# A change to a kernel

A Trainium2 kernel in raw Bass. Each change is traced through the code before it is run; then its result is given, and at the end why.

## The inputs

From the reference program:

~~~python
kernel_name = 'mk_rec_standalone_d1_rec_r8_24cf80'
~~~

The reference program's inputs, by name, type and shape:

~~~text
r_target_item: int32 [256, 2]
r_hist_item: int32 [256, 200, 2]
r_neg_hist_item: int32 [256, 200, 2]
r_hist_valid_lens: int32 [256]
r_sparse_feature: int32 [256, 8]
L0_rec_dense_feature: float32 [256, 16]
L0_rec_emb: float32 [12500, 32]
L0_rec_gru_wih: float32 [192, 64]
L0_rec_gru_whh: float32 [192, 64]
L0_rec_gru_bih: float32 [192]
L0_rec_gru_bhh: float32 [192]
L0_rec_augru_wih: float32 [192, 64]
L0_rec_augru_whh: float32 [192, 64]
L0_rec_augru_bih: float32 [192]
L0_rec_augru_bhh: float32 [192]
L0_rec_att_w1: float32 [256, 64]
L0_rec_att_b1: float32 [64]
L0_rec_att_w2: float32 [64, 16]
L0_rec_att_b2: float32 [16]
L0_rec_att_w3: float32 [16, 1]
L0_rec_att_b3: float32 [1]
L0_rec_bn_gamma: float32 [336]
L0_rec_bn_beta: float32 [336]
L0_rec_dnn_w1: float32 [336, 256]
L0_rec_dnn_b1: float32 [256]
L0_rec_dnn_w2: float32 [256, 128]
L0_rec_dnn_b2: float32 [128]
L0_rec_out_w: float32 [128, 1]
L0_rec_out_b: float32 [1]
~~~

## The kernel

This version passes the check below. Parts that the changes do not touch are left out, as marked.

~~~python
from contextlib import ExitStack
from itertools import count
from dataclasses import dataclass, replace
import concourse.bass as bass
from concourse import mybir
F32 = mybir.dt.float32
BF16 = mybir.dt.bfloat16
I32 = mybir.dt.int32
U32 = mybir.dt.uint32
ALU = mybir.AluOpType
ACT = mybir.ActivationFunctionType
AX = mybir.AxisListType
B, T, E, V = 256, 200, 32, 12500
D = 2 * E
HALF = D
P = 128
NSP = 8
ND = 16
HID1, HID2 = 256, 128
ATT1, ATT2 = 64, 16
BN_EPS = 1e-5
MASKED = 1e9
NG = 4
S = B // NG
UN = 8
BODIES = T // UN
MISC = 2 + NSP + 1
IDX = 2 * T
RING = 32
RB = UN * P
UNITS = 64
TABLE = 4 * 56
ROWS = T + 4 * P
R_, Z_, N_, HN_ = 0, 1, 2, 3
GG, AA, AG = 0, 1, 2
@dataclass(frozen=True)
class Phase:
    modes: tuple
    aug: bool
    att: int
    query: int
    att_before: int
    query_before: int
    first: tuple = ()
    second: tuple = ()
    reset: tuple = ()
    soft: int = -1
    clock: bool = False
    @property
    def width(self):
        return S * len(self.modes)
    @property
    def parts(self):
        if len(self.modes) == 2 and self.modes[0] == self.modes[1]:
            return ((self.modes[0], 0, 2 * S),)
        return tuple((m, k * S, S) for k, m in enumerate(self.modes))
ALONE = Phase((GG,), False, S, 0, S, 0, first=("x1",), second=("x2",), clock=True)
ALONE_FIRST = replace(ALONE, second=("x22",))
ALONE_RESET = replace(ALONE, reset=((1, 0),))
ALONE_LAST = replace(ALONE, first=("x3",))
SOFT_1 = Phase((GG, GG), False, 2 * S, 0, S, 0, first=("x3",), reset=((0, 0),), soft=0)
MIX_2 = Phase((AG, AG), True, 2 * S, 0, 2 * S, 0, first=("x3",), second=("x22",))
MIX_2_LAST = replace(MIX_2, second=())
SOFT_2 = Phase((AG, AG), True, 2 * S, 2, 2 * S, 0, first=("x3", "x4"), reset=((0, 1), (1, 0)), soft=1)
MIX_3 = Phase((AG, AG), True, 2 * S, 2, 2 * S, 2, first=("x3",), second=("x4",))
SOFT_3 = Phase((AG, AG), True, 2 * S, 2, 2 * S, 2, first=("x4",), reset=((1, 1),), soft=2)
MIX_4 = Phase((AG, AA), True, 2 * S, 2, 2 * S, 2, first=("x4",))
SOFT_4 = Phase((AG, AA), True, 0, 2, 2 * S, 2, reset=((1, 0),), soft=3)
REST = Phase((AA, AA), True, 0, 0, 0, 0)
def build_dien(nc, lens_row, lens_col, ints, dense, emb, gate_w, gate_b, att_w1, att_b1, att_w2, att_b2,
               att_w3, att_b3, bn_par, w1, b1, w2, b2, out_w, out_b, out):
    ctx = ExitStack()
    with ctx:
        def sb(name, shape, dt=F32):
            return ctx.enter_context(nc.sbuf_tensor(name, shape, dt))
        def bank(name):
            return ctx.enter_context(nc.psum_tensor(name, [P, 512], F32))
        def sem(name):
            return ctx.enter_context(nc.semaphore(name))
        ring = sb("ring", [P, RING * UN, P])
# ... lines 81 to 86 left out
        def early(shape, dt=F32):
            n = 1
            for k in shape:
                n *= k
            flat = ringf[:, spare[0]:spare[0] + n]
            spare[0] += n
            assert spare[0] <= RING * RB
            flat = flat if dt == F32 else flat.bitcast(dt)
            return flat if len(shape) == 1 else flat.rearrange("p (a b) -> p a b", a=shape[0])
# ... lines 96 to 111 left out
        perm_t = sb("perm_t", [P, 2, B])
# ... lines 113 to 115 left out
        gw = sb("gw", [P, 18, P])
        minus_r = sb("minus_r", [P, 3, P])
# ... lines 118 to 139 left out
        r_t = sb("r_t", [P, P])
        z_t = sb("z_t", [P, P])
# ... lines 142 to 145 left out
        keep_t = sb("keep_t", [P, P])
# ... lines 147 to 150 left out
        feat = [late[:, 0, :], late[:, 1, :], sb("feat2", [P, B])[:, :]]
        fnorm = [late[:, 2 + k, :] for k in range(3)]
        par = sb("par", [P, 3, 2])
        stats = sb("stats", [P, 3, 6])
        mv = sb("mv", [P, 3, 2])
        std = sb("std", [P, 3])
        sc = sb("sc", [P, 3])
        w1_sb = sb("w1_sb", [P, 3, HID1])
        b1_sb = sb("b1_sb", [P, 2])
        w2_sb = sb("w2_sb", [P, 2, HID2])
        b2_sb = sb("b2_sb", [P, 1])
        ow_sb = sb("ow_sb", [P, 1])
        ob_sb = sb("ob_sb", [1, 1])
        h1 = late[:, 5:7, :]
        h2 = late[:, 7, :]
        ycol = sb("ycol", [P, 2])
        yrow = late[0:1, 0, :]
        bank_r = [bank(f"bank_r{q}") for q in range(2)]
        bank_z = bank("bank_z")
        bank_n = [bank(f"bank_n{q}") for q in range(2)]
        turn_bank = bank("turn_bank")
        bank_1 = bank("bank_1")
        bank_2 = bank("bank_2")
        sort_bank = [bank_r[0], bank_r[1], bank_n[0], bank_n[1]]
        att_dram = nc.dram_tensor("att_dram", [NG, ROWS, S], F32, kind="Internal").ap()
        s_lens = sem("s_lens")
        s_raw = sem("s_raw")
        s_weights = sem("s_weights")
        s_dnn = sem("s_dnn")
        s_consts = sem("s_consts")
        s_dve = sem("s_dve")
        s_perm = sem("s_perm")
        s_plain = sem("s_plain")
        s_sorted = sem("s_sorted")
        s_bounds = sem("s_bounds")
        s_table = sem("s_table")
# ... lines 187 to 190 left out
        s_pair = [sem(f"s_pair{f}") for f in range(8)]
        s_turned = {k: sem(f"s_turned_{k}") for k in ("x1", "x2", "x3", "x4")}
        s_filed = {k: sem(f"s_filed_{k}") for k in ("x1", "x2", "x3", "x4")}
        s_target = sem("s_target")
        s_sparse = sem("s_sparse")
# ... lines 196 to 206 left out
        s_a1 = sem("s_a1")
# ... lines 208 to 227 left out
        s_h1c = sem("s_h1c")
        s_h2 = sem("s_h2")
        s_h2c = sem("s_h2c")
# ... lines 231 to 236 left out
        r_mm = sem("r_mm")
        z_mm = sem("z_mm")
        n_mm = sem("n_mm")
        r_ok = sem("r_ok")
        z_ok = sem("z_ok")
# ... lines 242 to 247 left out
        def limited(value, low, high):
            return value if isinstance(value, int) else value.with_bounds(min_val=low, max_val=high)
# ... lines 250 to 267 left out
            def loop(phase, low, high):
                with eng.Fori(0, high - low) as i:
                    one(phase, eng.snap(limited(low + i, 0, 4 * BODIES)))
# ... lines 271 to 284 left out
        def since(eng, plan, phase, body, g):
            known = {(SOFT_1, 0): 0, (SOFT_2, 1): 0, (SOFT_3, 2): 0, (SOFT_4, 3): 0}.get((phase, g))
            if known is not None:
                return known
            return larger(eng, f"since{g}", body - plan.e[g], 1, 1, 4 * BODIES)
        def bias(mode, g):
            return bias_col[:, 4 * mode + g:4 * mode + g + 1]
        def slot_of(eng, name, body):
            if isinstance(body, int):
                return body % RING * RB
            return held(eng, name, (body & (RING - 1)) * RB, 0, (RING - 1) * RB)
        def ticks(slot, tick, n, width):
            flat = ringf[:, bass.ds(limited(slot + tick * P, 0, (RING * UN - n) * P), n * P)]
            return flat if width == P else flat.rearrange("p (t c) -> p t c", c=P)[:, :, 0:width]
        gru_at = [(0, 0), (1, 0), (1, 1), (1, 0)]
        aug_at = [(0, 0), (0, 1), (1, 1), (1, 0)]
        def scores_of(eng, g, plan):
            k = (0, 1, 2, 1)[g]
            start = [0, plan.s2, plan.e[0], plan.e[1] + 1][g]
            first = UN if g == 0 else held(eng, "scores_at", start * UN + UN, UN, 52 * UN)
            return k, first
        block = ctx.enter_context(nc.Block())
        @block.sync
        def _(sp):
            sp.dma_start(lrow_i, lens_row).then_inc(s_lens, 16)
            sp.dma_start(lcol_i[:, :], lens_col).then_inc(s_lens, 16)
            sp.dma_start(raw[:, :, :], ints[:, :, 0:IDX + MISC]).then_inc(s_raw, 16)
            sp.dma_start(gw[:, 0:12, :], gate_w).then_inc(s_weights, 16)
            sp.dma_start(gw[0:D, 12:18, :], gate_w[0:D, 6:12, :]).then_inc(s_weights, 16)
            sp.dma_start(gw[D:P, 12:18, :], gate_w[D:P, 0:6, :]).then_inc(s_weights, 16)
            sp.dma_start(gb_col[:, 0:12], gate_b).then_inc(s_weights, 16)
            sp.dma_start(gb_col[0:D, 12:18], gate_b[0:D, 6:12]).then_inc(s_weights, 16)
# ... lines 317 to 324 left out
            sp.dma_start(par[:, :, :], bn_par).then_inc(s_dnn, 16)
            sp.dma_start(w1_sb[:, :, :], w1).then_inc(s_dnn, 16)
            sp.dma_start(b1_sb[:, :], b1).then_inc(s_dnn, 16)
            sp.dma_start(w2_sb[:, :, :], w2).then_inc(s_dnn, 16)
            sp.dma_start(b2_sb[:, :], b2).then_inc(s_dnn, 16)
            sp.dma_start(ow_sb[:, :], out_w).then_inc(s_dnn, 16)
            sp.dma_start(ob_sb[:, :], out_b).then_inc(s_dnn, 16)
# ... lines 332 to 339 left out
            def save_att(g):
                sp.wait_ge(s_ptc, g + 1)
                sp.dma_start(att_dram[g, 0:P, :], prob_t[:, 0, :]).then_inc(s_pd[g], 16)
                sp.dma_start(att_dram[g, P:T, :], prob_t[0:T - P, 1, :]).then_inc(s_pd[g], 16)
                sp.wait_ge(s_pd[g], 32)
            def rows_of(g, nxt):
                return held(sp, f"first{g}", (nxt - plan.e[g] - 1) * UN, 0, ROWS - UN)
            def load_att(g, first, at, landed):
                half, blk = aug_at[g]
                src = att_dram[g, bass.ds(first, UN), :].rearrange("(a t) d -> a t d", a=1)
                sp.dma_start(mult[half * D:(half + 1) * D, bass.ds(at, UN), blk * S:(blk + 1) * S],
                             src.to_broadcast([D, UN, S])).then_inc(landed, 16)
            def interest_slots(groups, body):
                return [slot_of(sp, f"keep{g}", body + plan.e[g] + 1 - starts[g]) for g in groups]
            def keep_interests(groups, slots, low, landed):
                for g, slot in zip(groups, slots):
                    half, blk = gru_at[g]
                    to_half, to_blk = aug_at[g]
                    dst = ringf[to_half * D:(to_half + 1) * D, bass.ds(slot, RB)].rearrange("p (t c) -> p t c", c=P)
                    sp.dma_start(dst[:, low:low + 4, to_blk * S:(to_blk + 1) * S],
                                 state[half * D:(half + 1) * D, low:low + 4, blk * S:(blk + 1) * S]).then_inc(landed, 16)
# ... lines 361 to 364 left out
            e = plan.e
            def one(phase, body, nxt=None):
                base = body * UN if isinstance(body, int) else sp.snap(body * UN)
                at, firsts, loads = None, [], 0
# ... lines 369 to 401 left out
        def _(pool):
            nc.gpsimd.iota(iota_b, pattern=[[1, B]], base=0, channel_multiplier=0,
                           allow_small_or_imprecise_dtypes=True).then_inc(s_consts, 1)
            nc.gpsimd.iota(iota_p[:, :], pattern=[[1, 1]], base=0, channel_multiplier=1,
                           allow_small_or_imprecise_dtypes=True).then_inc(s_consts, 1)
            nc.gpsimd.iota(pos2, pattern=[[S, NG], [0, 2], [1, S]], base=0, channel_multiplier=0,
                           allow_small_or_imprecise_dtypes=True).then_inc(s_consts, 1)
            nc.gpsimd.memset(ident[:, :], 0.0).then_inc(s_consts, 1)
            pool.wait_ge(s_consts, 4)
            nc.gpsimd.affine_select(out=ident[:, :], in_=ident[:, :], compare_op=ALU.not_equal, fill=1.0, base=0,
                                    pattern=[[-1, P]], channel_multiplier=1).then_inc(s_consts, 1)
            nc.gpsimd.iota(slot_no[:, :], pattern=[[1, T]], base=0, channel_multiplier=0,
                           allow_small_or_imprecise_dtypes=True).then_inc(s_consts, 1)
            def gather(dst, idx):
                return nc.gpsimd.indirect_dma_start(
                    out=dst, out_offset=None, in_=emb[:, :],
                    in_offset=bass.IndirectOffsetOnAxis(ap=idx, axis=0))
            def stage(f, g, unit, use):
                if not (isinstance(use, int) and use == 1):
                    pool.wait_ge(s_pair[f], (use - 1) * 64)
                at = limited(unit * 4, 0, TABLE - 4)
                nc.gpsimd.tensor_copy(stage_idx[:, f, :], table[:, g, bass.ds(at, 4)]).then_inc(s_stage[f], 1)
            def fetch(f):
                for k in range(2):
                    for i in range(2):
                        gather(fetched[:, f, k, i * E:(i + 1) * E],
                               stage_idx[:, f, 2 * k + i:2 * k + i + 1]).then_inc(s_pair[f], 16)
# ... lines 429 to 470 left out
            entry = (ALONE_LAST, SOFT_3)
            def one(phase, body, nxt=None):
                seq = sequence(phase, body)
                if not seq:
# ... lines 475 to 491 left out
            for c in range(2):
                for f in range(NSP):
                    gather(sparse[:, c, f * E:(f + 1) * E], misc_idx[:, c, 2 + f:3 + f]).then_inc(s_sparse, 16)
        @block.tensor
        def _(pe):
            mm = nc.tensor.matmul
            pe.wait_ge(s_perm, 1)
            for g in range(NG):
                for k in range(2):
                    last = mm(sort_bank[g][:, 0:IDX + MISC], perm2[:, k, g * P:(g + 1) * P], rows[:, k, :],
                              start=k == 0, stop=k == 1)
                last.then_inc(s_sorted, 1)
            pe.wait_ge(s_consts, 6)
            pe.wait_ge(s_plain, 1)
            for c in range(2):
                for k in range(2):
                    last = nc.tensor.transpose(bank_z[:, (2 * c + k) * P:(2 * c + k + 1) * P],
                                               perm[:, k, c * P:(c + 1) * P], ident[:, :])
            last.then_inc(s_permt, 1)
            pe.wait_ge(s_dnn, 128)
            for k in range(2):
                last = mm(bank_2[0:ND, 0:B], dense_sb[:, k, :], perm[:, k, :], start=k == 0, stop=k == 1)
            last.then_inc(s_dt, 1)
            def turn(keys, second, body, n0, n1):
                at = 2 * P if second else 0
                for key in keys:
                    use, units = use_of(key, body, n0, n1)
                    for f, landed in units:
                        pe.wait_ge(s_pair[f], landed * 64)
                        pair = fetched[:, f, :, :].rearrange("p k d -> p (k d)")
                        last = nc.tensor.transpose(turn_bank[:, at:at + P], pair, ident[:, :])
                        at += P
                    last.then_inc(s_turned[key[0:2]], 1)
            def use_of(key, body, n0, n1):
                if key == "x1":
                    return body + 2, ((0, body + 2), (1, body + 2))
                if key == "x2":
                    return body + 1, ((2, body + 1),)
                if key == "x22":
                    if isinstance(body, int):
                        return 1, ((2, 1), (3, 1))
                    return body, ((2, body), (3, n0 + 1))
                if key == "x3":
                    return n0 + 2, ((4, n0 + 2), (5, n0 + 2))
                return n1 + 1, ((6, n1 + 1), (7, n1 + 1))
            def seed(to, phase, g, x_of, first):
                for n, (mode, at, width) in enumerate(phase.parts):
                    out_ = to[:, 0:2 * phase.width]
                    if width < phase.width:
                        out_ = out_.rearrange("p (t c) -> p t c", t=2)[:, :, at:at + width]
                    x = x_of(phase.width)
                    if width < phase.width:
                        x = x.rearrange("p (t c) -> p t c", t=2)[:, :, at:at + width]
                    mm(out_, gw[:, 6 * mode + g, :], x, start=first and n == 0, stop=True, skip_group_check=True)
            def add_state(to, off, phase, u, w_of, h):
                for mode, at, width in phase.parts:
                    lo = off + u % 2 * phase.width + at
                    last = mm(to[:, lo:lo + width], w_of(mode), h[:, at:at + width], start=False, stop=True,
                              skip_group_check=True)
                return last
            def pair_of_states(p, width):
                two = state[:, 2 * p:2 * p + 2, :]
                return two.rearrange("p t c -> p (t c)") if width == P else two[:, :, 0:width]
            def att_layer1(p, width, m):
                pe.wait_ge(s_qh, m)
                pe.wait_ge(s_a1, m)
                mm(bank_1[:, 0:2 * width], aw1[:, 1, :], pair_of_states(p, width), start=True, stop=False)
                mm(bank_1[:, 0:2 * width], aw1[:, 3, :], qh[:, p % 2, 0:2 * width], start=False,
                   stop=True).then_inc(s_l1, 1)
            def att_layer2(p, width, m):
                pe.wait_ge(s_a1, m + 1)
                mm(bank_2[:, 0:2 * width], aw2[:, p, :], att1[:, 0:2 * width], start=p == 0, stop=p == 3,
                   skip_group_check=True).then_inc(s_l2, 1)
            def att_layer3(width, body1):
                pe.wait_ge(s_a2, body1)
                for k in range(2 * width // P):
                    last = mm(bank_2[:, 4 * S + 8 * k:4 * S + 8 * (k + 1)], att2[:, k * P:(k + 1) * P], aw3[:, :],
                              start=k == 0, stop=True, skip_group_check=True)
                last.then_inc(s_l3, 1)
            def att_turn(g):
                pe.wait_ge(s_prob, g + 1)
                nc.tensor.transpose(turn_bank[:, 0:S], prob[:, 0:P], ident[0:S, 0:S])
                nc.tensor.transpose(turn_bank[0:T - P, S:2 * S], prob[:, P:T], ident[0:S, 0:S]).then_inc(s_pt, 1)
            def keep_clock(bank_, n):
                for _ in range(n):
                    mm(bank_[:, 0:2 * P], ident[:, :], gw[:, 0:2, :], start=True, stop=True, skip_group_check=True)
            pe.wait_ge(s_setup, 1)
            keep_clock(bank_1, 8)
            pe.wait_ge(s_permc, 1)
            for f in (0, 1):
                pe.wait_ge(s_pair[f], 64)
                last = nc.tensor.transpose(turn_bank[:, f * P:(f + 1) * P],
                                           fetched[:, f, :, :].rearrange("p k d -> p (k d)"), ident[:, :])
            last.then_inc(s_turned["x1"], 1)
            pe.wait_ge(s_filed["x1"], 2)
            for to, g in ((bank_r[0], R_), (bank_z, Z_), (bank_n[0], N_)):
                seed(to, ALONE, g, lambda width: ticks(0, 0, 2, width), True)
            pe.wait_ge(s_target, 64)
            nc.tensor.transpose(bank_1[:, 0:P], target[:, :, :].rearrange("p c d -> p (c d)"),
                                ident[:, :]).then_inc(s_query, 1)
            pe.wait_ge(s_qcopy, 5)
            mm(bank_2[:, 0:4 * S], aw1[:, 0, :], query[:, :, :].rearrange("p k d -> p (k d)"), start=True,
               stop=True).then_inc(s_hq, 1)
            pe.wait_ge(s_hqs, 1)
            plan = Plan(pe)
            e = plan.e
            def filed_before(phase, body, n0, n1):
                if phase in (ALONE, ALONE_RESET, ALONE_LAST):
                    pe.wait_ge(s_filed["x2"], body * 2 + 2)
                if phase is SOFT_1:
                    pe.wait_ge(s_filed["x2"], body * 2 + 2)
                if phase in (MIX_2, MIX_2_LAST):
                    pe.wait_ge(s_filed["x2"], body * 2 + n0 * 2 - 2)
                if phase in (MIX_3, SOFT_3):
                    pe.wait_ge(s_filed["x4"], n1 * 2)
            def first_filed(phase, body, n0, n1):
                for key in phase.first:
                    pe.wait_ge(s_filed[key], use_of(key, body, n0, n1)[0] * 2)
            copied = {MIX_2: 1, MIX_2_LAST: 1, MIX_3: 2, SOFT_3: 2, MIX_4: 3}
            def one(phase, body, nxt=None):
                nxt = nxt or phase
                base = body * UN if isinstance(body, int) else pe.snap(body * UN)
                here, then = slot_of(pe, "here", body), slot_of(pe, "then", body + 1)
                sets = phase.first + phase.second
                n0 = n1 = None
                if "x3" in sets or phase in (MIX_2, MIX_2_LAST):
                    n0 = -1 if phase is ALONE_LAST else since(pe, plan, phase, body, 0)
                if "x4" in sets:
                    n1 = since(pe, plan, phase, body, 1)
                for u in range(UN):
                    q, t1 = u // 2 % 2, base + (u + 1)
                    w = phase.width
                    if u == 0:
                        filed_before(phase, body, n0, n1)
                    if u == 5 and phase.soft >= 0:
                        first_filed(phase, body, n0, n1)
                        if phase.soft == 3:
                            pe.wait_ge(s_ptc, 3)
                    pe.wait_ge(keep_ok, t1)
                    add_state(bank_r[q], 0, phase, u, lambda mode: minus_r[:, mode, :], keep_t)
                    pe.wait_ge(v_ok, t1)
                    add_state(bank_r[q], 0, phase, u, lambda mode: gw[:, 6 * mode + 3 + R_, :],
                              v_t).then_inc(r_mm, 1)
                    pe.wait_ge(state_ok, t1)
                    h = state[:, (u + UN - 1) % UN, :]
                    add_state(bank_n[q], 4 * S, phase, u, lambda mode: gw[:, 6 * mode + 3 + N_, :],
                              h).then_inc(n_mm, 1)
                    add_state(bank_z, 0, phase, u, lambda mode: gw[:, 6 * mode + 3 + Z_, :], h).then_inc(z_mm, 1)
                    m = body * 4 + (u // 2 + 1)
                    p = (u // 2 - 1) % 4
                    if u == 2 and phase.att_before:
                        att_layer3(phase.att_before, body + 1)
                    if u % 2 == 0:
                        width = phase.att_before if u == 0 else phase.att
                        if phase.clock:
                            pe.wait_ge(s_a1, m)
                            keep_clock(bank_1[:, 2 * P:4 * P], 1)
                        if width:
                            att_layer1(p, width, m)
                        tick, at = (u + 2, here) if u < UN - 2 else (0, then)
                        into = phase if u < UN - 2 else nxt
                        if u == UN - 2:
                            first_filed(phase, body, n0, n1)
                            if phase is MIX_3:
                                pe.wait_ge(s_filed["x4"], n1 * 2 + 1)
                        x_of = lambda width: ticks(at, tick, 2, width)
                        seed(bank_r[1 - q], into, R_, x_of, True)
                        seed(bank_n[1 - q], into, N_, x_of, True)
                    else:
                        width = phase.att_before if u == 1 else phase.att
                        tick, at = (u + 1, here) if u < UN - 1 else (0, then)
                        into = phase if u < UN - 1 else nxt
                        pe.wait_ge(z_ok, t1)
                        seed(bank_z, into, Z_, lambda width: ticks(at, tick, 2, width), True)
                        if width:
                            if u == 3 and phase.att_before:
                                pe.wait_ge(s_sc, body + 1)
                            att_layer2(p, width, m)
                    if u == 1 and phase.first:
                        if phase in copied:
                            pe.wait_ge(s_ptc, copied[phase])
                        turn(phase.first, False, body, n0, n1)
                    if u == 4 and phase.second:
                        first_filed(phase, body, n0, n1)
                        turn(phase.second, True, body, n0, n1)
                    if u == 5 and phase.soft >= 0:
                        att_turn(phase.soft)
            def one_and_sparse(phase, body, nxt=None):
                one(phase, body, nxt)
                if phase is SOFT_4:
                    pe.wait_ge(s_sparse, 16 * 2 * NSP)
                    for c in range(2):
                        for k in range(2):
                            last = nc.tensor.transpose(bank_1[:, (2 * c + k) * P:(2 * c + k + 1) * P],
                                                       sparse[:, c, k * P:(k + 1) * P], ident[:, :])
                    last.then_inc(s_spt, 1)
            run(pe, plan, one_and_sparse)
            for k, rows_ in enumerate((P, P, D + ND)):
                pe.wait_ge(s_norm, k + 1)
                for m in range(2):
                    last = mm(bank_r[m][:, 0:B], w1_sb[0:rows_, k, m * P:(m + 1) * P], fnorm[k][0:rows_, :],
                              start=k == 0, stop=k == 2)
                    if k == 2:
                        last.then_inc(s_h1, 1)
            for m in range(2):
                pe.wait_ge(s_h1c, m + 1)
                last = mm(bank_z[:, 0:B], w2_sb[:, m, :], h1[:, m, :], start=m == 0, stop=m == 1)
            last.then_inc(s_h2, 1)
            pe.wait_ge(s_h2c, 1)
            for c in range(2):
                last = mm(turn_bank[:, c:c + 1], h2[:, c * P:(c + 1) * P], ow_sb[:, :], start=True, stop=True)
            last.then_inc(s_y, 1)
            pe.wait_ge(s_yc, 1)
            for c in range(2):
                last = mm(bank_2[0:1, 0:B], ycol[:, c:c + 1], perm_t[:, c, :], start=c == 0, stop=c == 1)
            last.then_inc(s_yo, 1)
        @block.scalar
        def _(act):
            A = nc.scalar.activation
            def load_gate_functions():
                A(table_call[:, :], iota_p[:, :], ACT.Sigmoid)
            def zero(first, n):
                none = iota_p[:, 0:1].to_broadcast([P, n * RB])
                return A(ringf[:, first * RB:(first + n) * RB], none, ACT.Copy, scale=0.0)
            act.wait_ge(s_consts, 2)
            load_gate_functions()
            zero(0, 8).then_inc(s_zero, 1)
            zero(8, 8).then_inc(s_zero, 1)
            zero(16, 8).then_inc(s_zero, 1)
            act.wait_ge(s_permt, 1)
            for c in range(2):
                last = A(perm_t[:, c, :], bank_z[:, c * B:(c + 1) * B], ACT.Copy)
            last.then_inc(s_permc, 1)
            act.wait_ge(s_dt, 1)
            A(feat[2][D:D + ND, :], bank_2[0:ND, 0:B], ACT.Copy).then_inc(s_feat, 1)
            def file_pair(g, at, slot, q):
                half, blk = gru_at[g]
                src = turn_bank[q * D:(q + 1) * D, at:at + 2 * P].rearrange("p (w e j) -> p w e j", w=2, e=2)
                dst = ringf[half * D:(half + 1) * D, bass.ds(slot, RB)]
                dst = dst.rearrange("p (w q e c) -> p w q e c", w=2, q=2, e=2)[:, :, q, :, blk * S:(blk + 1) * S]
                return A(dst, src, ACT.Copy)
            def file_one(g, at, slot, q):
                half, blk = gru_at[g]
                src = turn_bank[q * D:(q + 1) * D, at:at + P].rearrange("p (e j) -> p e j", e=2)
                dst = ringf[half * D:(half + 1) * D, bass.ds(slot, RB // 2)]
                dst = dst.rearrange("p (q e c) -> p q e c", q=2, e=2)[:, q, :, blk * S:(blk + 1) * S]
                return A(dst, src, ACT.Copy)
            act.wait_ge(s_turned["x1"], 1)
            for q in range(2):
                file_pair(0, 0, 0, q).then_inc(s_filed["x1"], 1)
            act.wait_ge(s_query, 1)
            act.wait_ge(s_setup, 1)
            for half, k, c, e_ in ((0, 0, 0, 0), (1, 0, 0, 1), (1, 1, 1, 0), (1, 2, 1, 1), (1, 3, 1, 0)):
                A(query[half * D:(half + 1) * D, k, :], bank_1[c * D:(c + 1) * D, e_ * S:(e_ + 1) * S],
                  ACT.Copy).then_inc(s_qcopy, 1)
            plan = Plan(act)
            e = plan.e
            s2x2 = act.snap(plan.s2 * 2)
            def unit_slot(name, unit):
                return held(act, name, ((s2x2 + unit) & (2 * RING - 1)) * (RB // 2), 0, (2 * RING - 1) * (RB // 2))
            def file_set(keys, second, q, body, then, n0, n1):
                at = 2 * P if second else 0
                for key in keys:
                    if key == "x1":
                        act.wait_ge(s_turned["x1"], body + 2)
                        file_pair(0, at, then, q).then_inc(s_filed["x1"], 1)
                    if key == "x2":
                        act.wait_ge(s_turned["x2"], body + 1)
                        file_one(1, at, unit_slot("unit", body + 1), q).then_inc(s_filed["x2"], 1)
                    if key == "x22":
                        first = isinstance(body, int)
                        act.wait_ge(s_turned["x2"], 1 if first else body)
                        for k in range(2):
                            unit = k if first else n0 * 2 + e[0] + (k - 1)
                            file_one(1, at + k * P, unit_slot(f"unit{k}", unit), q).then_inc(s_filed["x2"], 1)
                    if key == "x3":
                        act.wait_ge(s_turned["x3"], n0 + 2)
                        file_pair(2, at, then, q).then_inc(s_filed["x3"], 1)
                    if key == "x4":
                        act.wait_ge(s_turned["x4"], n1 + 1)
                        file_pair(3, at, then, q).then_inc(s_filed["x4"], 1)
                    at += 2 * P
            def att_relu1(width, m):
                act.wait_ge(s_l1q, m)
                act.wait_ge(s_l2, m)
                A(att1[:, 0:2 * width], bank_1[:, 0:2 * width], ACT.Relu).then_inc(s_a1, 1)
            def att_relu2(width, seen):
                act.wait_ge(s_l2, seen)
                A(att2[:, 0:2 * width], bank_2[:, 0:2 * width], ACT.Relu, bias=ab2[:, :]).then_inc(s_a2, 1)
            def exps(g):
                k, first = scores_of(act, g, plan)
                act.wait_ge(s_max, g + 1)
                A(prob[:, :], score[:, k, bass.ds(first, T)], ACT.Exp, bias=smx[:, :],
                  accum_out=ssum[:, :]).then_inc(s_exp, 1)
                load_gate_functions()
            def one(phase, body, nxt=None):
                base = body * UN if isinstance(body, int) else act.snap(body * UN)
                then = slot_of(act, "then", body + 1)
                sets = phase.first + phase.second
                n0 = n1 = None
                if "x3" in sets or phase is MIX_2:
                    n0 = -1 if phase is ALONE_LAST else since(act, plan, phase, body, 0)
                if "x4" in sets:
                    n1 = since(act, plan, phase, body, 1)
                w = phase.width
                for u in range(UN):
                    q, t1 = u // 2 % 2, base + (u + 1)
                    lo = u % 2 * w
                    act.wait_ge(r_mm, t1)
                    for mode, at, width in phase.parts:
                        last = A(r_t[:, at:at + width], bank_r[q][:, lo + at:lo + at + width], ACT.Sigmoid,
                                 bias=bias(mode, R_))
                    last.then_inc(r_ok, 1)
                    act.wait_ge(z_mm, t1)
                    for mode, at, width in phase.parts:
                        last = A(z_t[:, at:at + width], bank_z[:, lo + at:lo + at + width], ACT.Sigmoid,
                                 bias=bias(mode, Z_))
                    last.then_inc(z_ok, 1)
                    if u % 2:
                        width = phase.att_before if u == 1 else phase.att
                        if width:
                            att_relu1(width, body * 4 + (u // 2 + 1))
                    act.wait_ge(pre_ok, t1)
                    A(n_t[:, 0:w], bank_n[q][:, lo:lo + w], ACT.Tanh).then_inc(n_ok, 1)
                    if u == 1 and phase.att_before:
                        att_relu2(phase.att_before, body * 4 + 2)
                    if u in (2, 3):
                        file_set(phase.first, False, u - 2, body, then, n0, n1)
                    if u in (5, 6):
                        file_set(phase.second, True, u - 5, body, then, n0, n1)
                    if u == 3 and phase.soft >= 0:
                        exps(phase.soft)
            run(act, plan, one)
            A(table_call[:, :], iota_p[:, :], ACT.Sqrt)
            act.wait_ge(s_var, 1)
            A(std[:, :], mv[:, :, 1], ACT.Sqrt).then_inc(s_std, 1)
            for m in range(2):
                act.wait_ge(s_h1, m + 1)
                A(h1[:, m, :], bank_r[m][:, 0:B], ACT.Relu, bias=b1_sb[:, m:m + 1]).then_inc(s_h1c, 1)
            act.wait_ge(s_h2, 1)
            A(h2[:, :], bank_z[:, 0:B], ACT.Relu, bias=b2_sb[:, :]).then_inc(s_h2c, 1)
        @block.vector
        def _(dve):
            v = nc.vector
            linked = [0]
            def link(ins):
                linked[0] += 1
                ins.then_inc(s_dve, 1)
                dve.wait_ge(s_dve, linked[0])
            dve.wait_ge(s_lens, 32)
            dve.wait_ge(s_consts, 3)
            v.tensor_scalar(lrow_i, lrow_i, 0.0, float(T), ALU.max, ALU.min)
            link(v.tensor_scalar(lcol_i[:, :], lcol_i[:, :], 0.0, float(T), ALU.max, ALU.min))
# ... lines 845 to 912 left out
            for k, free in enumerate((state_ok, v_ok, keep_ok, s_qh, s_a1, s_l2, s_low, s_high)):
                v.memset(v_t[:, k:k + 1], 0.0).then_inc(free, 1)
            v.memset(z_t[:, :], 0.0).then_inc(s_setup, 1)
            v.memset(mult[:, :, :], 1.0)
            v.memset(score[:, :, :], 0.0)
# ... lines 918 to 928 left out
            def pair_view(tile_ap, width):
                return tile_ap.rearrange("p (t c) -> p t c", t=2)
            def twice(src, k, width):
                one_ = src[:, k:k + width // S, :].rearrange("p k d -> p (k d)")
                return one_.rearrange("p (o d) -> p o d", o=1).to_broadcast([P, 2, width])
            def att_query(k, width, p):
                v.tensor_tensor(pair_view(qh[:, p % 2, 0:2 * width], width), twice(query, k, width),
                                state[:, 2 * p:2 * p + 2, 0:width], ALU.mult).then_inc(s_qh, 1)
            def att_add_query(k, width, m):
                to = pair_view(bank_1[:, 0:2 * width], width)
                dve.wait_ge(s_l1, m)
                v.tensor_tensor(to, to, twice(hq, k, width), ALU.add).then_inc(s_l1q, 1)
            def file_scores(width, body):
                dve.wait_ge(s_l3, body + 1)
                for t in range(2):
                    to = bass.ds(limited(body * UN + t, 0, 80 * UN + 1), 4, step=2)
                    if width == S:
                        src = bank_2[t * S:(t + 1) * S, 4 * S:4 * S + 8].rearrange("p (g s) -> p s g", s=2)
                        last = v.tensor_copy(score[:, 0:2, to], src)
                    else:
                        src = bank_2[:, 4 * S + 8 * t:4 * S + 8 * (t + 1)].rearrange("p (g s) -> p s g", s=2)
                        v.tensor_copy(score[:, 0:2, to], src[0:S])
                        last = v.tensor_copy(score[:, 2:3, to], src[S:2 * S, 1:2])
                last.then_inc(s_sc, 1)
            def score_max(g):
                k, first = scores_of(dve, g, plan)
                x = score[:, k, bass.ds(first, T)]
                dve.wait_ge(s_sc, e[g] + 1)
                link(v.scalar_tensor_tensor(x, x, ab3[:, :], prob[:, :], ALU.add, ALU.add))
                link(v.reduce_max(smx[:, :], x, AX.X))
                v.tensor_scalar(smx[:, :], smx[:, :], -1.0, None, ALU.mult).then_inc(s_max, 1)
            def masks(g):
                link(v.tensor_scalar(mask[:, :], slot_no[:, :], len_f[:, g:g + 1], None, ALU.is_lt))
                link(v.tensor_scalar(prob[:, :], mask[:, :], 1.0, MASKED, ALU.subtract, ALU.mult))
            def normalise(g):
                dve.wait_ge(s_exp, g + 1)
                link(v.reciprocal(ssum[:, :], ssum[:, :]))
                v.scalar_tensor_tensor(prob[:, :], prob[:, :], ssum[:, :], mask[:, :], ALU.mult,
                                       ALU.mult).then_inc(s_prob, 1)
            def copy_turned(g):
                dve.wait_ge(s_pt, g + 1)
                v.tensor_copy(prob_t[:, 0, :], turn_bank[:, 0:S])
                v.tensor_copy(prob_t[0:T - P, 1, :], turn_bank[0:T - P, S:2 * S]).then_inc(s_ptc, 1)
            attended = {MIX_2: 1, MIX_2_LAST: 1, SOFT_2: 1, MIX_3: 2, SOFT_3: 2, MIX_4: 3, SOFT_4: 3, REST: 4}
            def one(phase, body, nxt=None):
                base = body * UN if isinstance(body, int) else dve.snap(body * UN)
                w = phase.width
# ... lines 976 to 981 left out
                for u in range(UN):
                    q, t1 = u // 2 % 2, base + (u + 1)
                    lo, hn = u % 2 * w, 4 * S + u % 2 * w
                    before, after = state[:, (u + UN - 1) % UN, 0:w], state[:, u, 0:w]
                    dve.wait_ge(r_ok, t1)
                    dve.wait_ge(n_mm, t1)
                    for mode, at, width in phase.parts:
                        last = v.scalar_tensor_tensor(m_t[:, at:at + width], bank_n[q][:, hn + at:hn + at + width],
                                                      bias(mode, HN_), r_t[:, at:at + width], ALU.add, ALU.mult)
                    last.then_inc(mul_ok, 1)
                    dve.wait_ge(mul_ok, t1)
                    for mode, at, width in phase.parts:
                        to = bank_n[q][:, lo + at:lo + at + width]
                        last = v.scalar_tensor_tensor(to, m_t[:, at:at + width], bias(mode, N_), to, ALU.add, ALU.add)
                    last.then_inc(pre_ok, 1)
                    dve.wait_ge(z_ok, t1)
                    share = z_t[:, 0:w]
                    if phase.aug:
# ... lines 1000 to 1012 left out
                    if u == UN // 2 and phase is not REST:
                        dve.wait_ge(s_high, base * 4 + 1)
                    dve.wait_ge(n_ok, t1)
                    last = v.tensor_tensor(v_t[:, 0:w], share, n_t[:, 0:w], ALU.mult)
                    for half, blk in clear:
                        link(last)
                        last = v.memset(v_t[half * D:(half + 1) * D, blk * S:(blk + 1) * S], 0.0)
                    last.then_inc(v_ok, 1)
                    dve.wait_ge(v_ok, t1 + 1)
                    dve.wait_ge(keep_ok, t1 + 1)
                    v.tensor_tensor(after, v_t[:, 0:w], keep_t[:, 0:w], ALU.subtract).then_inc(state_ok, 1)
                    if u % 2 == 0:
                        width, k = (phase.att_before, phase.query_before) if u == 0 else (phase.att, phase.query)
                        if width:
                            att_add_query(k, width, body * 4 + (u // 2 + 1))
                    elif phase.att:
                        dve.wait_ge(state_ok, t1 + 1)
                        att_query(phase.query, phase.att, u // 2)
                    if u == 1 and phase.soft >= 0:
# ... lines 1032 to 1070 left out
SERIAL = count()
def held(eng, name, value, low, high):
    out = eng.alloc_register(f"{name}_{next(SERIAL)}")
    eng.reg_mov(out, eng.to_reg(value))
    return bass.RuntimeValue.of_register_unchecked(out, min_val=low, max_val=high)
def larger(eng, name, a, b, low, high):
    out = eng.alloc_register(f"{name}_{next(SERIAL)}")
    eng.reg_alu(out, eng.to_reg(a), eng.to_reg(b), ALU.max)
    return bass.RuntimeValue.of_register_unchecked(out, min_val=low, max_val=high)
def smaller(eng, name, a, b, low, high):
    out = eng.alloc_register(f"{name}_{next(SERIAL)}")
    eng.reg_alu(out, eng.to_reg(a), eng.to_reg(b), ALU.min)
    return bass.RuntimeValue.of_register_unchecked(out, min_val=low, max_val=high)
def _twice(w):
    import numpy as np
    n, m = w.shape
    o = np.zeros((2 * n, 2 * m), w.dtype)
    o[:n, :m] = w
    o[n:, m:] = w
    return o
def kernel(**inputs):
# ... lines 1092 to 1142 left out
    aps = [nc.dram_tensor(k, a.shape, mybir.dt.from_np(a.dtype), kind="ExternalInput").ap()
           for k, a in arrays.items()]
    out = nc.dram_tensor("out", (1, B), F32, kind="ExternalOutput").ap()
# ... lines 1146 to 1149 left out
~~~

## The check

Each version is built for the chip and then run in the instruction-level simulator with its race detector on. The run must end, and the outputs must be finite and agree with the reference within bounds. A version can fail by a data race, a semaphore race, a deadlock, NaN or inf, wrong values, a read of memory that it has not written, or a refusal by the build. The simulator fills memory that was never written with NaN and refuses most reads of bytes that still belong to an earlier tile.

## Change 1, to the kernel above

~~~diff
--- before.py
+++ after.py
@@ -45,7 +45,6 @@
     second: tuple = ()
     reset: tuple = ()
     soft: int = -1
-    clock: bool = False
     @property
     def width(self):
         return S * len(self.modes)
@@ -54,7 +53,7 @@
         if len(self.modes) == 2 and self.modes[0] == self.modes[1]:
             return ((self.modes[0], 0, 2 * S),)
         return tuple((m, k * S, S) for k, m in enumerate(self.modes))
-ALONE = Phase((GG,), False, S, 0, S, 0, first=("x1",), second=("x2",), clock=True)
+ALONE = Phase((GG,), False, S, 0, S, 0, first=("x1",), second=("x2",))
 ALONE_FIRST = replace(ALONE, second=("x22",))
 ALONE_RESET = replace(ALONE, reset=((1, 0),))
 ALONE_LAST = replace(ALONE, first=("x3",))
@@ -63,9 +62,9 @@
 MIX_2_LAST = replace(MIX_2, second=())
 SOFT_2 = Phase((AG, AG), True, 2 * S, 2, 2 * S, 0, first=("x3", "x4"), reset=((0, 1), (1, 0)), soft=1)
 MIX_3 = Phase((AG, AG), True, 2 * S, 2, 2 * S, 2, first=("x3",), second=("x4",))
-SOFT_3 = Phase((AG, AG), True, 2 * S, 2, 2 * S, 2, first=("x4",), reset=((1, 1),), soft=2)
-MIX_4 = Phase((AG, AA), True, 2 * S, 2, 2 * S, 2, first=("x4",))
-SOFT_4 = Phase((AG, AA), True, 0, 2, 2 * S, 2, reset=((1, 0),), soft=3)
+SOFT_3 = Phase((AG, AG), True, S, 2, 2 * S, 2, first=("x4",), reset=((1, 1),), soft=2)
+MIX_4 = Phase((AG, AA), True, S, 2, S, 2, first=("x4",))
+SOFT_4 = Phase((AG, AA), True, 0, 2, S, 2, reset=((1, 0),), soft=3)
 REST = Phase((AA, AA), True, 0, 0, 0, 0)
 def build_dien(nc, lens_row, lens_col, ints, dense, emb, gate_w, gate_b, att_w1, att_b1, att_w2, att_b2,
                att_w3, att_b3, bn_par, w1, b1, w2, b2, out_w, out_b, out):
@@ -165,13 +164,14 @@
         h2 = late[:, 7, :]
         ycol = sb("ycol", [P, 2])
         yrow = late[0:1, 0, :]
-        bank_r = [bank(f"bank_r{q}") for q in range(2)]
-        bank_z = bank("bank_z")
+        bank_rz = [bank(f"bank_rz{q}") for q in range(2)]
+        spare_bank = bank("spare_bank")
         bank_n = [bank(f"bank_n{q}") for q in range(2)]
         turn_bank = bank("turn_bank")
         bank_1 = bank("bank_1")
         bank_2 = bank("bank_2")
-        sort_bank = [bank_r[0], bank_r[1], bank_n[0], bank_n[1]]
+        sort_bank = [bank_rz[0], bank_rz[1], bank_n[0], bank_n[1]]
+        ZO = 4 * S
         att_dram = nc.dram_tensor("att_dram", [NG, ROWS, S], F32, kind="Internal").ap()
         s_lens = sem("s_lens")
         s_raw = sem("s_raw")
@@ -505,7 +505,7 @@
             pe.wait_ge(s_plain, 1)
             for c in range(2):
                 for k in range(2):
-                    last = nc.tensor.transpose(bank_z[:, (2 * c + k) * P:(2 * c + k + 1) * P],
+                    last = nc.tensor.transpose(spare_bank[:, (2 * c + k) * P:(2 * c + k + 1) * P],
                                                perm[:, k, c * P:(c + 1) * P], ident[:, :])
             last.then_inc(s_permt, 1)
             pe.wait_ge(s_dnn, 128)
@@ -534,15 +534,16 @@
                 if key == "x3":
                     return n0 + 2, ((4, n0 + 2), (5, n0 + 2))
                 return n1 + 1, ((6, n1 + 1), (7, n1 + 1))
-            def seed(to, phase, g, x_of, first):
+            def seed(to, off, phase, g, x_of):
                 for n, (mode, at, width) in enumerate(phase.parts):
-                    out_ = to[:, 0:2 * phase.width]
+                    out_ = to[:, off:off + 2 * phase.width]
                     if width < phase.width:
                         out_ = out_.rearrange("p (t c) -> p t c", t=2)[:, :, at:at + width]
                     x = x_of(phase.width)
                     if width < phase.width:
                         x = x.rearrange("p (t c) -> p t c", t=2)[:, :, at:at + width]
-                    mm(out_, gw[:, 6 * mode + g, :], x, start=first and n == 0, stop=True, skip_group_check=True)
+                    mm(out_, gw[:, 6 * mode + g, :], x, start=off == 0 and n == 0, stop=True,
+                       skip_group_check=True)
             def add_state(to, off, phase, u, w_of, h):
                 for mode, at, width in phase.parts:
                     lo = off + u % 2 * phase.width + at
@@ -584,8 +585,8 @@
                                            fetched[:, f, :, :].rearrange("p k d -> p (k d)"), ident[:, :])
             last.then_inc(s_turned["x1"], 1)
             pe.wait_ge(s_filed["x1"], 2)
-            for to, g in ((bank_r[0], R_), (bank_z, Z_), (bank_n[0], N_)):
-                seed(to, ALONE, g, lambda width: ticks(0, 0, 2, width), True)
+            for to, off, g in ((bank_rz[0], 0, R_), (bank_rz[0], ZO, Z_), (bank_n[0], 0, N_)):
+                seed(to, off, ALONE, g, lambda width: ticks(0, 0, 2, width))
             pe.wait_ge(s_target, 64)
             nc.tensor.transpose(bank_1[:, 0:P], target[:, :, :].rearrange("p c d -> p (c d)"),
                                 ident[:, :]).then_inc(s_query, 1)
@@ -628,41 +629,36 @@
                         if phase.soft == 3:
                             pe.wait_ge(s_ptc, 3)
                     pe.wait_ge(keep_ok, t1)
-                    add_state(bank_r[q], 0, phase, u, lambda mode: minus_r[:, mode, :], keep_t)
+                    add_state(bank_rz[q], 0, phase, u, lambda mode: minus_r[:, mode, :], keep_t)
                     pe.wait_ge(v_ok, t1)
-                    add_state(bank_r[q], 0, phase, u, lambda mode: gw[:, 6 * mode + 3 + R_, :],
+                    add_state(bank_rz[q], 0, phase, u, lambda mode: gw[:, 6 * mode + 3 + R_, :],
                               v_t).then_inc(r_mm, 1)
                     pe.wait_ge(state_ok, t1)
                     h = state[:, (u + UN - 1) % UN, :]
                     add_state(bank_n[q], 4 * S, phase, u, lambda mode: gw[:, 6 * mode + 3 + N_, :],
                               h).then_inc(n_mm, 1)
-                    add_state(bank_z, 0, phase, u, lambda mode: gw[:, 6 * mode + 3 + Z_, :], h).then_inc(z_mm, 1)
+                    add_state(bank_rz[q], ZO, phase, u, lambda mode: gw[:, 6 * mode + 3 + Z_, :],
+                              h).then_inc(z_mm, 1)
                     m = body * 4 + (u // 2 + 1)
                     p = (u // 2 - 1) % 4
                     if u == 2 and phase.att_before:
                         att_layer3(phase.att_before, body + 1)
+                    tick, at = (u // 2 * 2 + 2, here) if u < UN - 2 else (0, then)
+                    into = phase if u < UN - 2 else nxt
+                    x_of = lambda width: ticks(at, tick, 2, width)
                     if u % 2 == 0:
                         width = phase.att_before if u == 0 else phase.att
-                        if phase.clock:
-                            pe.wait_ge(s_a1, m)
-                            keep_clock(bank_1[:, 2 * P:4 * P], 1)
                         if width:
                             att_layer1(p, width, m)
-                        tick, at = (u + 2, here) if u < UN - 2 else (0, then)
-                        into = phase if u < UN - 2 else nxt
                         if u == UN - 2:
                             first_filed(phase, body, n0, n1)
                             if phase is MIX_3:
                                 pe.wait_ge(s_filed["x4"], n1 * 2 + 1)
-                        x_of = lambda width: ticks(at, tick, 2, width)
-                        seed(bank_r[1 - q], into, R_, x_of, True)
-                        seed(bank_n[1 - q], into, N_, x_of, True)
+                        seed(bank_rz[1 - q], 0, into, R_, x_of)
                     else:
                         width = phase.att_before if u == 1 else phase.att
-                        tick, at = (u + 1, here) if u < UN - 1 else (0, then)
-                        into = phase if u < UN - 1 else nxt
-                        pe.wait_ge(z_ok, t1)
-                        seed(bank_z, into, Z_, lambda width: ticks(at, tick, 2, width), True)
+                        seed(bank_rz[1 - q], ZO, into, Z_, x_of)
+                        seed(bank_n[1 - q], 0, into, N_, x_of)
                         if width:
                             if u == 3 and phase.att_before:
                                 pe.wait_ge(s_sc, body + 1)
@@ -689,13 +685,13 @@
             for k, rows_ in enumerate((P, P, D + ND)):
                 pe.wait_ge(s_norm, k + 1)
                 for m in range(2):
-                    last = mm(bank_r[m][:, 0:B], w1_sb[0:rows_, k, m * P:(m + 1) * P], fnorm[k][0:rows_, :],
+                    last = mm(bank_rz[m][:, 0:B], w1_sb[0:rows_, k, m * P:(m + 1) * P], fnorm[k][0:rows_, :],
                               start=k == 0, stop=k == 2)
                     if k == 2:
                         last.then_inc(s_h1, 1)
             for m in range(2):
                 pe.wait_ge(s_h1c, m + 1)
-                last = mm(bank_z[:, 0:B], w2_sb[:, m, :], h1[:, m, :], start=m == 0, stop=m == 1)
+                last = mm(spare_bank[:, 0:B], w2_sb[:, m, :], h1[:, m, :], start=m == 0, stop=m == 1)
             last.then_inc(s_h2, 1)
             pe.wait_ge(s_h2c, 1)
             for c in range(2):
@@ -720,7 +716,7 @@
             zero(16, 8).then_inc(s_zero, 1)
             act.wait_ge(s_permt, 1)
             for c in range(2):
-                last = A(perm_t[:, c, :], bank_z[:, c * B:(c + 1) * B], ACT.Copy)
+                last = A(perm_t[:, c, :], spare_bank[:, c * B:(c + 1) * B], ACT.Copy)
             last.then_inc(s_permc, 1)
             act.wait_ge(s_dt, 1)
             A(feat[2][D:D + ND, :], bank_2[0:ND, 0:B], ACT.Copy).then_inc(s_feat, 1)
@@ -799,12 +795,12 @@
                     lo = u % 2 * w
                     act.wait_ge(r_mm, t1)
                     for mode, at, width in phase.parts:
-                        last = A(r_t[:, at:at + width], bank_r[q][:, lo + at:lo + at + width], ACT.Sigmoid,
+                        last = A(r_t[:, at:at + width], bank_rz[q][:, lo + at:lo + at + width], ACT.Sigmoid,
                                  bias=bias(mode, R_))
                     last.then_inc(r_ok, 1)
                     act.wait_ge(z_mm, t1)
                     for mode, at, width in phase.parts:
-                        last = A(z_t[:, at:at + width], bank_z[:, lo + at:lo + at + width], ACT.Sigmoid,
+                        last = A(z_t[:, at:at + width], bank_rz[q][:, ZO + lo + at:ZO + lo + at + width], ACT.Sigmoid,
                                  bias=bias(mode, Z_))
                     last.then_inc(z_ok, 1)
                     if u % 2:
@@ -827,9 +823,9 @@
             A(std[:, :], mv[:, :, 1], ACT.Sqrt).then_inc(s_std, 1)
             for m in range(2):
                 act.wait_ge(s_h1, m + 1)
-                A(h1[:, m, :], bank_r[m][:, 0:B], ACT.Relu, bias=b1_sb[:, m:m + 1]).then_inc(s_h1c, 1)
+                A(h1[:, m, :], bank_rz[m][:, 0:B], ACT.Relu, bias=b1_sb[:, m:m + 1]).then_inc(s_h1c, 1)
             act.wait_ge(s_h2, 1)
-            A(h2[:, :], bank_z[:, 0:B], ACT.Relu, bias=b2_sb[:, :]).then_inc(s_h2c, 1)
+            A(h2[:, :], spare_bank[:, 0:B], ACT.Relu, bias=b2_sb[:, :]).then_inc(s_h2c, 1)
         @block.vector
         def _(dve):
             v = nc.vector
~~~

### Trace

1. The diff in order.
- `clock` leaves `Phase` and `ALONE`.
- `SOFT_3` gets att S. `MIX_4` gets att S and att_before S. `SOFT_4` gets att_before S.
- `bank_r[0..1]` and `bank_z` become `bank_rz[0..1]` and `spare_bank`, with `ZO = 4 * S` = 256. `sort_bank` follows.
- The perm transposes and the second dense layer move to `spare_bank`.
- `seed` gains `off` and starts only for `off == 0 and n == 0`. The first three seeds follow.
- In `one` on PE, the Z add goes to `bank_rz[q]` at ZO. The `keep_clock` block with its `s_a1` wait and the `z_ok` wait are removed. The R seed stays at even u; the Z and N seeds go to odd u, into bank 1-q.
- The dense layers and ACT reads are renamed. ACT reads Z from `bank_rz[q][:, ZO + lo + at...]`.

2. Is there PSUM room? Two rz, one spare, two n, turn, 1 and 2 make eight banks of 512 fp32 columns, which is the whole of PSUM. R takes columns 0:2w, at most 0:256. Z takes 256:512 at most. The ranges do not overlap and each matmul output stays within one bank.

3. Do the narrower attention widths fit together? A body's last pair is handled in the next body at u=0 with `att_before`. SOFT_3 keeps att_before 2S for a 2S predecessor and then makes its own pairs with att S. MIX_4 takes S and yields S, and SOFT_4 takes S. Group 3 sits at `gru_at[3] = (1, 0)`, block 0, and `scores_of` reads k=1 for it. `file_scores` at width S writes `score[:, 0:2, to]`, which includes k=1. Query slot 2 holds c=1, e_=1 on half 1, which is group 3. Group 2's last pair is filed in SOFT_3 at width 2S. The `sequence` and plan lines are partly left out, but the printed widths agree.

4. Do the written-bits work with one start per bank? Before the loop, R seeds `bank_rz[0]` at offset 0 with start, then Z seeds at 256 without start. Per the Trainium skill's PSUM page, a starting matmul clears the bits of the whole bank on the quadrants written, and a later one without the flag overwrites where the bit is clear. Z therefore overwrites. At u=0, R seeds bank 1 with start; at u=1, Z seeds bank 1 at 256 and overwrites. No Z write to bank 1 falls between them. At u=2, R adds at 0:w and Z adds at 256:256+w onto set bits. At u=3 the second halves are used. For two-part phases, the n=1 matmul writes other columns whose bits are clear. `bank_n` has off 0 and starts, and its HN half at 4S then overwrites at u even and u odd in different columns. The values are right.

5. Are the seed ticks right? u=0 and u=1 give tick 2; u=2 and u=3 give 4; u=4 and u=5 give 6. At u=6 and u=7, `u < UN - 2` fails, so tick 0, `then` and `nxt` are used. The `first_filed` wait at u=6 precedes u=7 on the PE queue. The lambda's `at` and `tick` are evaluated at once within the same u.

6. Does dropping `pe.wait_ge(z_ok, t1)` lose an order? At u=1 the Z seed goes to bank 1, last used for Z by the previous body's tick 7. DVE waits `z_ok` for that tick before the multiplication into `v_t`, and PE waits `v_ok` and `state_ok` for the current tick before coming here. The R seed at u=0 into that bank is covered the same way. N at u=1 targets the other bank, whose Tanh precedes `n_ok`, hence `v_ok`. Those reads are closed. The removed `s_a1` wait guarded `keep_clock`'s write in `bank_1`; that write is gone too, and `att_layer1` has its own `s_a1` wait.

7. What of the two regions of one bank within a single tick? Take body 0, u=0, q=0, t1=1. PE runs:
- `wait keep_ok 1`, then the R add with `minus_r`;
- `wait v_ok 1`, then the R add with `.then_inc(r_mm, 1)`;
- `wait state_ok 1`, then the `bank_n[0]` add with `n_mm`;
- `add_state(bank_rz[q], ZO, ...)`, columns 256:320 of `bank_rz[0]`, with `z_mm`.

ACT runs `act.wait_ge(r_mm, t1)` and then the Sigmoid that reads `bank_rz[0][:, 0:64]`. Only after that does it increment `r_ok`.

8. Does any wait put PE's Z write after ACT's R read? PE would need `r_ok` 1 or something derived from it. `state_ok` 1 is the initial memset's increment. For a middle tick, say body 3, u=4, t1=29, `state_ok` 29 is the end of DVE's tick 28, whose inputs are `v_ok` and `keep_ok` 29. Neither depends on ACT's R Sigmoid of tick 29, because `r_ok` 29 comes later. The last tick, body 24, u=7, t1=200, has the same form. So PE waits for nothing between `r_mm` and the Z add that ACT's read would have to satisfy.

9. Could the order hold the other way, Z write before R read? ACT waits only for `r_mm`, carried by the R matmul issued before the N and Z matmuls. It waits for `z_mm` after the R read. The two accesses are unordered in both directions, on the same bank and all 128 partitions. Previously R was in `bank_r[q]` and Z in `bank_z`, so this meeting could not happen.

10. Do disjoint columns excuse it? The PSUM page says a TensorE write and a ScalarE read on one bank and quadrant collide even at disjoint columns, and asks for guards by bank rather than address. The surrounding code guards in that way: `pe.wait_ge(s_sc, body + 1)` stands before a write to `bank_2[:, 0:2 * width]` though DVE reads columns from 4*S, and `first_filed` precedes the second `turn` into other columns of `turn_bank`. The conflict is real and recurs every tick.

11. Other pairs in `bank_rz[q]`: the next tick's R add waits `keep_ok` and `v_ok`, and `v_ok` follows DVE's wait for `z_ok`. The dense tail reads `bank_rz[m]` after `s_h1`, with nothing else written there. These are ordered.

12. Weighing: arithmetic, bits, widths and slots hold, and no wait forms a cycle. The fault is the unordered pair of PE's Z add and ACT's R Sigmoid in one bank, first met at tick 1. The forecast is a report of a PSUM bank conflict. The remaining doubt is whether the detector counts disjoint columns of one bank.

Verdict before the run: it fails with a data race (chance of passing: 24 in 100).

### Result

The version failed with a data race.

~~~text
PsumBankConflict: PSUM bank conflict (core 0): Activation READ(bank_rz0) and the earlier PE WRITE(bank_rz0) both use PSUM bank 0, partitions 0-31, and nothing orders them: the earlier instruction is PE instruction #33 and engine Activation is only synchronized with PE instructions through #31.
Prior Instruction I-3059 :  PE Matmult out=[dt.float32@bank_rz0_set+256:[[512, 128], [1, 64]]] in=[dt.float32@state_set+896:[[1024, 128], [1, 64]], dt.float32@gw_set+512:[[2304, 128], [1, 128]]] start_tensor_calc=False stop_tensor_calc=True tile_size=(128, 128) tile_position=(0, 0)  update:S[z_mm]++1
Current Instruction I-5798 : ACT Activation wait:S[r_mm]>=1 out=[dt.float32@r_t_set:[[128, 128], [1, 64]]] in=[dt.float32@bank_rz0_set:[[512, 128], [1, 64]], dt.float32@bias_col_set:[[12, 128], [1, 1]], 1, 0] func=ActivationFunctionType.Sigmoid  update:S[r_ok]++1
~~~

## Trying a fix

Steps 7 to 9 found this: PE #33 is the first Z add, columns 256:320 of `bank_rz0`, raising `z_mm`; Activation's R Sigmoid waits only for `r_mm`, hence #31. While R and Z share a bank, the repair must order both; moving ACT's own `z_mm` wait ahead does, without adding a PE wait.

~~~diff
--- before.py
+++ after.py
@@ -795,9 +795,9 @@
                     lo = u % 2 * w
                     act.wait_ge(r_mm, t1)
+                    act.wait_ge(z_mm, t1)
                     for mode, at, width in phase.parts:
                         last = A(r_t[:, at:at + width], bank_rz[q][:, lo + at:lo + at + width], ACT.Sigmoid,
                                  bias=bias(mode, R_))
                     last.then_inc(r_ok, 1)
-                    act.wait_ge(z_mm, t1)
                     for mode, at, width in phase.parts:
                         last = A(z_t[:, at:at + width], bank_rz[q][:, ZO + lo + at:ZO + lo + at + width], ACT.Sigmoid,
~~~

With `z_mm` at t1 reached, every R and Z write of the tick precedes both Sigmoids. After `r_mm`, PE's Z add needs only `state_ok` t1, from the previous tick, so no wait cycle forms. PE's next write to the bank follows `v_ok`, which follows DVE's `z_ok` wait; the seeds between go to the other bank. Counts and space stay the same. The remaining risk is a hidden fault in the moved seeds or in the attention widths, whose callers are partly left out. Chance of passing: 88 in 100.

The patched version passed the check.

The run confirms the order by `z_mm`, with the new seeds and widths in place; the patched version was not run on a chip. It cures the fault and gives up overlap of the R Sigmoid with the N and Z adds. "PE's next write to the bank follows `v_ok`" is false for even u: the `minus_r` add waits only for `keep_ok`, whose producer is left out, so that order was a guess.

## Why change 1 failed

The deciding rule is by bank and quadrant, not by column, as the PSUM page of the Trainium skill states. Before the change, separate banks for R and Z protected these lines without any wait. A chip can be harmed too, whenever the two accesses overlap in time: the page measures a TensorE write against a ScalarE read as a collision error, disjoint columns included, and says that colliding readers mostly get wrong data.

The trace in hindsight. The forecast was right, by the right cause. Steps 7 to 10 decided it. Step 8's "The last tick, body 24, u=7, t1=200" is unsupported: the last body comes from the left-out `Plan`, and the printed bounds reach `4 * BODIES` = 100. The pair is unordered in any body, so nothing depends on it. Step 11 gives the next R add both `keep_ok` and `v_ok`, but the first of its two matmul groups, with `minus_r`, waits for `keep_ok` alone. Step 3 rested partly on left-out plan lines. The result settles the doubt in step 12: disjoint columns of one bank count as a conflict. The trace named no second fault, and the patched version passed without another repair.

To carry over. When two PSUM accumulators are packed into one bank and share a 32-partition quadrant, check that every access of one engine to either is ordered, in one direction or the other, against every access of another engine to the other, because disjoint columns do not separate them.
